# A change to a kernel

A Trainium2 kernel in Tile for eight cores. Each change is traced through the code before it is run; then its result is given, and at the end why.

## The inputs

From the reference program:

~~~python
kernel_name = 'mk_prb_d1_jaxref_r4_d640e3'
~~~

The reference program's inputs, by name, type and shape, before any split over the cores:

~~~text
L0_attn_hidden_states: bfloat16 [16, 512, 256]
L0_attn_up_w: bfloat16 [512, 256]
L0_attn_gate_w: bfloat16 [512, 256]
L0_attn_conv_w: bfloat16 [512, 4]
L0_attn_conv_b: bfloat16 [512]
L0_attn_q_w: bfloat16 [64, 512]
L0_attn_k_w: bfloat16 [64, 512]
L0_attn_g_w: bfloat16 [64, 512]
L0_attn_g_b: bfloat16 [64]
L0_attn_tau_w: bfloat16 [64, 512]
L0_attn_tau_b: bfloat16 [64]
L0_attn_ig_w1: bfloat16 [16, 512]
L0_attn_ig_w2: bfloat16 [512, 16]
L0_attn_ig_b2: bfloat16 [512]
L0_attn_residual_weight: bfloat16 [512]
L0_attn_norm_weight: bfloat16 [512]
L0_attn_down_w: bfloat16 [256, 512]
L0_ffn_w1_w: bfloat16 [1024, 256]
L0_ffn_w1_s: bfloat16 [1024]
L0_ffn_w2_w: bfloat16 [1024, 256]
L0_ffn_w2_s: bfloat16 [1024]
L0_ffn_h1_w: bfloat16 [1024, 1024]
L0_ffn_h1_s: bfloat16 [1024]
L0_ffn_h2_w: bfloat16 [1024, 1024]
L0_ffn_h2_s: bfloat16 [1024]
L0_ffn_w3_w: bfloat16 [256, 1024]
L0_ffn_w3_s: bfloat16 [256]
~~~

## The kernel

This version passes the check below. Lines that stand in the diff are not repeated here, as marked.

~~~python
import numpy as np
import ml_dtypes
from concourse import mybir
from concourse.bass import AP
BF = mybir.dt.bfloat16
F = mybir.dt.float32
U8 = mybir.dt.uint8
AF = mybir.ActivationFunctionType
OP = mybir.AluOpType
ALL8 = ("core_a", "core_b", "hbm")
def input_shard_spec():
    return {
        "L0_attn_hidden_states": (ALL8, None, None),
        "L0_ffn_w1_w": (ALL8, None),
        "L0_ffn_w2_w": (ALL8, None),
        "L0_ffn_h1_w": (ALL8, None),
        "L0_ffn_h2_w": (ALL8, None),
        "L0_ffn_w3_w": (None, ALL8),
    }
LEVELS_FINE = (16, 8, 4, 2, 1)
def _masks():
    m = np.zeros((128, 6, 32), np.uint8)
    j = np.arange(32)[:, None]
    i = np.arange(32)[None, :]
    for n, h in enumerate(LEVELS_FINE):
        ok = (j // (2 * h) == i // (2 * h)) & (j % (2 * h) < h) & (i % (2 * h) >= h)
        m[:, n, :] = np.tile(ok, (4, 1))
    m[:, 5, :] = np.tile(j == i, (4, 1))
    return m
def kernel(tc, ins, outs):
    nc = tc.nc
    V, G, S, T = nc.vector, nc.gpsimd, nc.scalar, nc.tensor
    A = lambda n: ins["L0_attn_" + n]
    W = lambda n: ins["L0_ffn_" + n]
    import contextlib
    with contextlib.ExitStack() as es:
        p = es.enter_context(tc.sbuf_pool(name="main", bufs=1))
        wk = es.enter_context(tc.sbuf_pool(name="work", bufs=2))
        pp = es.enter_context(tc.psum_pool(name="psum", bufs=1))
        def mm():
# ... lines 41 to 46 stand in the diff
        w12 = p.tile([128, 2, 256], BF, name="w12")
        upw = p.tile([128, 4, 256], BF, name="upw", tag="sh0")
        h1w = p.tile([128, 1024], BF, name="h1w", tag="sh1")
        qkgt = p.tile([128, 2, 512], BF, name="qkgt", tag="sh2")
        gatew = p.tile([128, 4, 256], BF, name="gatew", tag="sh3")
        ig1w = p.tile([16, 512], BF, name="ig1w")
        ig2w = p.tile([128, 4, 16], BF, name="ig2w")
        h2w = p.tile([128, 1024], BF, name="h2w", tag="sh4")
        w3w = p.tile([128, 2, 128], BF, name="w3w")
        downw = p.tile([128, 2, 512], BF, name="downw", tag="sh5")
        NV = 52
        vrow = p.tile([NV, 128], BF, name="vrow")
        cwb = p.tile([128, 4, 4], BF, name="cwb")
        msk = p.tile([128, 6, 32], U8, name="msk")
        off = {}
        r0 = 0
        vsrc = {}
        for nm, src, n in (("cb", A("conv_b"), 4), ("s1", W("w1_s"), 8), ("s2", W("w2_s"), 8), ("sh1", W("h1_s"), 8),
                           ("sh2", W("h2_s"), 8), ("s3", W("w3_s"), 2), ("igb", A("ig_b2"), 4),
                           ("rw", A("residual_weight"), 4), ("nw", A("norm_weight"), 4)):
            off[nm] = r0
            vsrc[nm] = (vrow[r0:r0 + n, :], src.rearrange("(t p) -> t p", p=128))
            r0 += n
        for nm in ("g_b", "tau_b"):
            off[nm] = r0
# ... lines 72 to 122 stand in the diff
        xn = p.tile([128, 8, 256], BF, name="xn", tag="sh8")
        xnT = p.tile([128, 2, 1024], BF, name="xnT")
        mA = p.tile([128, 4, 128], BF, name="mA")
        mB = p.tile([128, 8, 128], BF, name="mB", tag="sh6")
        mC = p.tile([128, 10, 128], BF, name="mC", tag="sh7")
# ... lines 128 to 133 stand in the diff
            for a in range(2):
                for c in range(4):
# ... lines 136 to 216 stand in the diff
                for kt in range(2):
                    T.matmul(ps[:], lhsT=eA[:, m, 2 * w + kt, :], rhs=xnT[:, kt, b * 512:b * 512 + 512], start=kt == 0, stop=kt == 1)
# ... lines 219 to 281 stand in the diff
                T.matmul(ps[:], lhsT=ig2T[:, t * 128:t * 128 + 128], rhs=zs[b][:], start=True, stop=True)
# ... lines 283 to 372 stand in the diff
                    sl = slice(64 * b, 64 * b + 64)
                    po = 32 * (n % 4)
                    T.matmul(ps[b][po:po + 32, o + (n // 4) * 32:o + (n // 4) * 32 + 32], lhsT=L[sl, n * 32:n * 32 + 32],
                             rhs=R[sl, n * 32:n * 32 + 32], start=True, stop=True, tile_position=(64 * b, po))
        def fine_out(ps, o, n):
# ... lines 378 to 458 stand in the diff
~~~

## The check

Each version is built for the chip and then run in the instruction-level simulator with its race detector on. The run must end, and the outputs must be finite and agree with the reference within bounds. A version can fail by a data race, a semaphore race, a deadlock, NaN or inf, wrong values, a read of memory that it has not written, or a refusal by the build. The simulator fills memory that was never written with NaN and refuses most reads of bytes that still belong to an earlier tile. Tile gives a tile its slot at its first write; tiles of one tag take their slots in the order in which the code first writes them, while other ready work may be reordered; a deadlock over slots is found when the kernel is built.

## Change 1, to the kernel above

~~~diff
--- before.py
+++ after.py
@@ -41,6 +41,8 @@
             return pp.tile([128, 512], F, tag="mm", bufs=6, name="mm")
         def tp(shape, dt):
             return pp.tile(shape, dt, tag="tp", bufs=2, name="tp")
+        EN = mybir.EngineType
+        es.enter_context(tc.manual_schedule(engines={EN.Activation, EN.DVE, EN.PE, EN.Pool, EN.SP}))
         ident = p.tile([128, 128], BF, name="ident")
         x_sb = p.tile([128, 8, 256], BF, name="x_sb")
         xv = A("hidden_states").rearrange("b (t p) d -> p b t d", p=128)
@@ -72,51 +74,53 @@
             for b in range(2):
                 vsrc[nm, b] = (vrow[r0:r0 + 1, 64 * b:64 * b + 64], A(nm).rearrange("(o k) -> o k", o=1))
             r0 += 1
-        Q = nc.sync.dma_start
+        col = lambda nm, i=0: vec[:, off[nm] + i:off[nm] + i + 1]
+        Q, Q2 = nc.sync.dma_start, nc.scalar.dma_start
         Q(out=x_sb[:, 0:4, :], in_=xv[:, 0])
-        Q(out=x_sb[:, 4:8, :], in_=xv[:, 1])
-        Q2 = nc.scalar.dma_start
         Q2(out=ident[:], in_=nc.inline_tensor(np.eye(128, dtype=ml_dtypes.bfloat16), name="identity_c")[:, :])
         Q(out=w12[:, 0], in_=W("w1_w")[:, :])
         Q2(out=w12[:, 1], in_=W("w2_w")[:, :])
         Q(out=upw[:], in_=A("up_w").rearrange("(t p) i -> p t i", p=128))
-        Q2(out=h1w[:], in_=W("h1_w")[:, :])
-        Q3 = nc.gpsimd.dma_start
-        Q3(out=cwb[:], in_=A("conv_w").rearrange("(t p) w -> p t w", p=128))
-        for q, k in ((Q, "cb"), (Q2, "s1"), (Q, "s2"), (Q2, "s3"), (Q, "sh1"), (Q2, "sh2"), (Q, "igb"), (Q2, "rw"), (Q, "nw"),
-                     (Q2, ("g_b", 0)), (Q2, ("g_b", 1)), (Q2, ("tau_b", 0)), (Q2, ("tau_b", 1))):
-            q(out=vsrc[k][0], in_=vsrc[k][1])
+        Q(out=x_sb[:, 4:8, :], in_=xv[:, 1])
         Q(out=gatew[:], in_=A("gate_w").rearrange("(t p) i -> p t i", p=128))
+        Q(out=h1w[:], in_=W("h1_w")[:, :])
+        Q(out=cwb[:], in_=A("conv_w").rearrange("(t p) w -> p t w", p=128))
+        for k in ("cb", "s1", "s2", "s3", "sh1", "sh2", "igb", "rw", "nw", ("g_b", 0), ("g_b", 1), ("tau_b", 0), ("tau_b", 1)):
+            Q(out=vsrc[k][0], in_=vsrc[k][1])
+        Q(out=h2w[:], in_=W("h2_w")[:, :])
+        Q(out=w3w[:], in_=W("w3_w").rearrange("(t p) c -> p t c", p=128))
         for n, nm in enumerate(("q_w", "k_w", "g_w", "tau_w")):
             Q(out=qkgt[64 * (n % 2):64 * (n % 2) + 64, n // 2, :], in_=A(nm)[:, :])
-        Q(out=h2w[:], in_=W("h2_w")[:, :])
-        Q(out=w3w[:], in_=W("w3_w").rearrange("(t p) c -> p t c", p=128))
         Q(out=ig1w[:], in_=A("ig_w1")[:, :])
         Q(out=ig2w[:], in_=A("ig_w2").rearrange("(t p) r -> p t r", p=128))
+        Q(out=downw[:], in_=A("down_w").rearrange("(t p) d -> p t d", p=128))
         Q(out=msk[:], in_=nc.inline_tensor(_masks(), name="level_masks_c")[:, :, :])
-        Q(out=downw[:], in_=A("down_w").rearrange("(t p) d -> p t d", p=128))
+        epsc = p.tile([128, 1], F, name="epsc")
+        V.memset(epsc[:], 1e-5)
+        warm = p.tile([128, 1], F, name="warm")
+        S.activation(warm[:], epsc[:], AF.Ln)
+        mhalf = p.tile([128, 8], F, name="mhalf")
+        V.memset(mhalf[:], -0.5)
+        lnc = p.tile([128, 1], F, name="lnc")
+        V.memset(lnc[:], float(8 * np.log(2.0)))
+        ones1 = p.tile([128, 2], BF, name="ones1")
+        V.memset(ones1[:], 1.0)
+        onesf = p.tile([128, 1], F, name="onesf")
+        V.memset(onesf[:], 1.0)
+        xT = p.tile([128, 4, 2, 516], BF, name="xT", tag="r2")
+        V.memset(xT[:, :, :, 0:4], 0.0)
         ones_bd = p.tile([128, 128], BF, name="ones_bd")
         V.memset(ones_bd[:], 0.0)
         V.memset(ones_bd[0:64, 0:64], 1.0)
         V.memset(ones_bd[64:128, 64:128], 1.0)
-        ones1 = p.tile([128, 2], BF, name="ones1")
-        V.memset(ones1[:], 1.0)
-        onesf = p.tile([128, 1], F, name="onesf")
-        V.memset(onesf[:], 1.0)
-        mhalf = p.tile([128, 8], F, name="mhalf")
-        V.memset(mhalf[:], -0.5)
-        lnc = p.tile([128, 1], F, name="lnc")
-        V.memset(lnc[:], float(8 * np.log(2.0)))
         igA = p.tile([128, 4, 32], BF, name="igA")
         V.memset(igA[:], 0.0)
         igB = p.tile([128, 4, 4, 32], BF, name="igB")
         V.memset(igB[:], 0.0)
-        xT = p.tile([128, 4, 2, 516], BF, name="xT", tag="r2")
-        V.memset(xT[:, :, :, 0:4], 0.0)
         fd = p.tile([128, 2, 4, 32], BF, name="fd")
-        V.memset(fd[:], 0.0)
         AT = p.tile([128, 2, 4, 512], BF, name="AT")
-        es.enter_context(tc.manual_schedule(engines={mybir.EngineType.Activation}))
+        G.memset(fd[:], 0.0)
+        G.memset(AT[:, :, 0, :], 0.0)
         st = p.tile([128, 8, 6], F, name="st")
         mv = p.tile([128, 8, 2], F, name="mv")
         rstd = p.tile([128, 8], F, name="rstd")
@@ -128,6 +132,13 @@
         eA = p.tile([128, 8, 4, 128], BF, name="eA", tag="r1")
         eB = p.tile([128, 8, 8, 128], BF, name="eB", tag="r0")
         eC = p.tile([128, 8, 10, 128], BF, name="eC")
+        shT = p.tile([128, 4, 2, 512], BF, name="shT")
+        sg = p.tile([128, 4, 2, 512], BF, name="sg")
+        hA = p.tile([128, 8, 1024], BF, name="hA")
+        hB = p.tile([128, 8, 1024], BF, name="hB")
+        vec = p.tile([128, NV], F, name="vec")
+        cw = p.tile([128, 4, 4], F, name="cw")
+        gbh = p.tile([128, 5], F, name="gbh")
         def transposed(src, name, idx, eng):
             out = p.tile([128, 2, 512], BF, name=name)
             ps = tp([128, 2, 4, 128], BF)
@@ -136,81 +147,50 @@
                     T.transpose(ps[:, a, c, :], idx(src, a, c), ident[:])
             eng(out[:], ps[:].rearrange("p a c d -> p a (c d)"))
             return out
-        for b in range(2):
+        def stats(b):
             for t in range(4 * b, 4 * b + 4):
                 V.bn_stats(st[:, t, :], x_sb[:, t, :])
                 V.bn_aggr(mv[:, t, :], st[:, t, :])
             sl = slice(4 * b, 4 * b + 4)
-            V.tensor_scalar(rstd[:, sl], mv[:, sl, 1], 1e-5, None, op0=OP.add)
-            G.tensor_tensor(rstd[:, sl], rstd[:, sl], mhalf[:, 0:4], op=OP.pow)
+            S.activation(rstd[:, sl], mv[:, sl, 1], AF.Ln, bias=epsc[:, 0:1])
+            S.activation(rstd[:, sl], rstd[:, sl], AF.Exp, scale=-0.5)
+        def normed(b):
             for t in range(4 * b, 4 * b + 4):
                 V.tensor_scalar(xn[:, t, :], x_sb[:, t, :], mv[:, t, 0:1], rstd[:, t:t + 1], op0=OP.subtract, op1=OP.mult)
-            if b == 0:
-                ps = tp([128, 4, 128], BF)
-                for n in range(4):
-                    T.transpose(ps[:, n, :], w12[:, n // 2, (n % 2) * 128:(n % 2) * 128 + 128], ident[:])
-                S.copy(mA[:], ps[:])
-                upT = transposed(upw, "upT", lambda s, a, c: s[:, c, a * 128:a * 128 + 128], S.copy)
+        def xnT_of(b):
             ps = tp([128, 2, 4, 128], BF)
+            for t in range(4):
+                for kt in range(2):
+                    T.transpose(ps[:, kt, t, :], xn[:, 4 * b + t, kt * 128:kt * 128 + 128], ident[:])
+            S.copy(xnT[:, 0, 512 * b:512 * b + 512], ps[:, 0].rearrange("p t c -> p (t c)"))
+            V.tensor_copy(xnT[:, 1, 512 * b:512 * b + 512], ps[:, 1].rearrange("p t c -> p (t c)"))
+        def up(t, b, ev):
+            ps = mm()
             for kt in range(2):
-                for t in range(4):
-                    T.transpose(ps[:, kt, t, :], xn[:, 4 * b + t, kt * 128:kt * 128 + 128], ident[:])
-            S.copy(xnT[:, :, 512 * b:512 * b + 512], ps[:].rearrange("p k t c -> p k (t c)"))
-            if b == 0:
-                ps = tp([128, 8, 128], BF)
-                for n in range(8):
-                    T.transpose(ps[:, n, :], h1w[:, n * 128:n * 128 + 128], ident[:])
-                S.copy(mB[:], ps[:])
-        vec = p.tile([128, NV], F, name="vec")
-        ps = tp([128, NV], BF)
-        T.transpose(ps[:], vrow[:], ident[0:NV, 0:NV])
-        V.tensor_copy(vec[:], ps[:])
-        cw = p.tile([128, 4, 4], F, name="cw")
-        V.tensor_copy(cw[:], cwb[:])
-        col = lambda nm, i=0: vec[:, off[nm] + i:off[nm] + i + 1]
-        shT = p.tile([128, 4, 2, 512], BF, name="shT")
-        convs = []
-        for t in range(4):
-            for b in range(2):
-                ps = mm()
-                for kt in range(2):
-                    T.matmul(ps[:], lhsT=upT[:, kt, t * 128:t * 128 + 128], rhs=xnT[:, kt, b * 512:b * 512 + 512], start=kt == 0, stop=kt == 1)
-                S.copy(xT[:, t, b, 4:516], ps[:])
+                T.matmul(ps[:], lhsT=upT[:, kt, t * 128:t * 128 + 128], rhs=xnT[:, kt, b * 512:b * 512 + 512], start=kt == 0, stop=kt == 1)
+            ev(xT[:, t, b, 4:516], ps[:])
+        def gate(t, b):
+            ps = mm()
+            for kt in range(2):
+                T.matmul(ps[:], lhsT=gateT[:, kt, t * 128:t * 128 + 128], rhs=xnT[:, kt, b * 512:b * 512 + 512], start=kt == 0, stop=kt == 1)
+            S.activation(sg[:, t, b, :], ps[:], AF.Silu)
+        cvs = {}
+        def conv(t):
             E = G if t == 2 else V
-            c0 = wk.tile([128, 2, 512], BF, name="c0" if t != 2 else "c0p", bufs=2 if t != 2 else 1)
+            c0 = cvs[t] = wk.tile([128, 2, 512], BF, name=f"c0_{t}", bufs=1)
             c1 = wk.tile([128, 2, 512], BF, name="c1" if t != 2 else "c1p", bufs=1)
-            for j in range(4):
-                dst = c0 if j == 0 else c1
-                E.tensor_scalar(dst[:], xT[:, t, :, 1 + j:513 + j], cw[:, t, j:j + 1], None, op0=OP.mult)
-                if j:
-                    E.tensor_tensor(c0[:], c0[:], c1[:], op=OP.add)
-            convs.append(c0)
+            if t == 2:
+                E.tensor_scalar(c0[:], xT[:, t, :, 1:513], cw[:, t, 0:1], col("cb", t), op0=OP.mult, op1=OP.add)
+            else:
+                S.activation(c0[:], xT[:, t, :, 1:513], AF.Identity, bias=col("cb", t), scale=cw[:, t, 0:1])
+            yield
+            for j in range(1, 4):
+                E.tensor_scalar(c1[:], xT[:, t, :, 1 + j:513 + j], cw[:, t, j:j + 1], None, op0=OP.mult)
+                yield
+                E.tensor_tensor(c0[:], c0[:], c1[:], op=OP.add)
+                yield
         def conv_silu(t):
-            S.activation(shT[:, t], convs[t][:], AF.Silu, bias=col("cb", t))
-        with tc.collective(replica_groups=[list(range(8))], shared_outs=[eA[:], eB[:], eC[:]], sems=3) as cc:
-            for i, (sem, e, m) in enumerate(zip(cc.sems, (eA, eB, eC), (mA, mB, mC))):
-                if i == 2:
-                    ps = tp([128, 8, 128], BF)
-                    for n in range(8):
-                        T.transpose(ps[:, n, :], h2w[:, n * 128:n * 128 + 128], ident[:])
-                    V.tensor_copy(mC[:, 0:8], ps[:])
-                    for n in range(2):
-                        V.tensor_scalar(w3w[:, n, :], w3w[:, n, :], col("s3", n), None, op0=OP.mult)
-                    ps = tp([128, 2, 128], BF)
-                    for n in range(2):
-                        T.transpose(ps[:, n, :], w3w[:, n, :], ident[:])
-                    V.tensor_copy(mC[:, 8:10], ps[:])
-                n = cc.remote_dma_broadcast_einops(e[:], m[:], remote_sem=sem, repeat="R p f g -> S p R f g")
-                cc.wait_inc(sem, n, acquire=[e[:]])
-        gateT = transposed(gatew, "gateT", lambda s, a, c: s[:, c, a * 128:a * 128 + 128], V.tensor_copy)
-        sg = p.tile([128, 4, 2, 512], BF, name="sg")
-        def gate(t):
-            for b in range(2):
-                ps = mm()
-                for kt in range(2):
-                    T.matmul(ps[:], lhsT=gateT[:, kt, t * 128:t * 128 + 128], rhs=xnT[:, kt, b * 512:b * 512 + 512], start=kt == 0, stop=kt == 1)
-                S.activation(sg[:, t, b, :], ps[:], AF.Silu)
-        hA = p.tile([128, 8, 1024], BF, name="hA")
+            S.activation(shT[:, t], cvs[t][:], AF.Silu)
         def l1(b, m):
             pa, pb = mm(), mm()
             for w, ps in ((0, pa), (1, pb)):
@@ -219,63 +199,228 @@
             sil = wk.tile([128, 512], BF, name="sil", bufs=3)
             S.activation(sil[:], pa[:], AF.Silu, scale=col("s1", m))
             V.scalar_tensor_tensor(hA[:, m, b * 512:b * 512 + 512], pb[:], col("s2", m), sil[:], op0=OP.mult, op1=OP.mult)
-        gate(0)
-        conv_silu(0)
-        gate(1)
-        l1(0, 0)
-        l1(0, 1)
-        conv_silu(1)
-        gate(2)
-        l1(0, 2)
-        l1(0, 3)
-        conv_silu(3)
-        gate(3)
-        wT = transposed(qkgt, "wT", lambda s, a, c: s[:, a, c * 128:c * 128 + 128], V.tensor_copy)
-        for m in range(4, 8):
+        def take(gen, n):
+            for _ in range(n):
+                if next(gen, 0) == 0:
+                    return
+        with tc.collective(replica_groups=[list(range(8))], shared_outs=[eA[:], eB[:], eC[:]], sems=3) as cc:
+            def share(i, e, m):
+                n = cc.remote_dma_broadcast_einops(e[:], m[:], remote_sem=cc.sems[i], repeat="R p f g -> S p R f g")
+                cc.wait_inc(cc.sems[i], n, acquire=[e[:]])
+            ps = tp([128, 4, 128], BF)
+            for n in range(4):
+                T.transpose(ps[:, n, :], w12[:, n // 2, (n % 2) * 128:(n % 2) * 128 + 128], ident[:])
+            S.copy(mA[:], ps[:])
+            share(0, eA, mA)
+            stats(0)
+            normed(0)
+            upT = transposed(upw, "upT", lambda s, a, c: s[:, c, a * 128:a * 128 + 128], S.copy)
+            xnT_of(0)
+            ps = tp([128, 8, 128], BF)
+            for n in range(8):
+                T.transpose(ps[:, n, :], h1w[:, n * 128:n * 128 + 128], ident[:])
+            S.copy(mB[:], ps[:])
+            share(1, eB, mB)
+            stats(1)
+            normed(1)
+            for t in range(4):
+                up(t, 0, S.copy)
+            gateT = transposed(gatew, "gateT", lambda s, a, c: s[:, c, a * 128:a * 128 + 128], S.copy)
+            xnT_of(1)
+            ps = tp([128, NV], BF)
+            T.transpose(ps[:], vrow[:], ident[0:NV, 0:NV])
+            V.tensor_copy(vec[:], ps[:])
+            V.tensor_copy(cw[:], cwb[:])
+            c_ = {t: conv(t) for t in range(4)}
+            up(2, 1, V.tensor_copy)
+            take(c_[2], 7)
+            up(0, 1, V.tensor_copy)
+            take(c_[0], 3)
+            up(1, 1, S.copy)
+            up(3, 1, S.copy)
+            gate(0, 0)
+            gate(1, 0)
+            take(c_[0], 2)
+            ps = tp([128, 8, 128], BF)
+            for n in range(8):
+                T.transpose(ps[:, n, :], h2w[:, n * 128:n * 128 + 128], ident[:])
+            S.copy(mC[:, 0:8], ps[:])
+            take(c_[0], 2)
+            take(c_[1], 1)
+            for n in range(2):
+                V.tensor_scalar(w3w[:, n, :], w3w[:, n, :], col("s3", n), None, op0=OP.mult)
+            gate(2, 0)
+            gate(3, 0)
+            ps = tp([128, 2, 128], BF)
+            for n in range(2):
+                T.transpose(ps[:, n, :], w3w[:, n, :], ident[:])
+            S.copy(mC[:, 8:10], ps[:])
+            take(c_[1], 2)
+            conv_silu(0)
+            share(2, eC, mC)
+        for t in range(4):
+            gate(t, 1)
+        take(c_[1], 1)
+        for m in range(8):
             l1(0, m)
-        conv_silu(2)
-        gbh = p.tile([128, 5], F, name="gbh")
+            if m < 4:
+                take(c_[1], 1)
+            if m == 3:
+                conv_silu(1)
+                take(c_[3], 1)
+            if m > 3:
+                take(c_[3], 1)
+            if m == 5:
+                wT = transposed(qkgt, "wT", lambda s, a, c: s[:, a, c * 128:c * 128 + 128], S.copy)
         V.tensor_scalar(gbh[:, 0:1], col("tau_b"), 0.5, None, op0=OP.mult)
         V.tensor_scalar(gbh[:, 1:5], vec[:, off["igb"]:off["igb"] + 4], 0.5, None, op0=OP.mult)
-        pg = {}
-        for n in (2, 3, 1, 0):
+        for m in range(8):
+            l1(1, m)
+            if m < 2:
+                take(c_[3], 1)
+            if m == 2:
+                conv_silu(3)
+            if m == 5:
+                conv_silu(2)
+            if m == 3:
+                V.tensor_copy(igB[:, :, :, 0:16], ig2w[:].unsqueeze(2).to_broadcast([128, 4, 4, 16]))
+                ps = tp([128, 4, 16], BF)
+                for c in range(4):
+                    T.transpose(ps[:, c, :], ig1w[:, c * 128:c * 128 + 128], ident[0:16, 0:16])
+                V.tensor_copy(igA[:, :, 0:16], ps[:])
+            if m == 6:
+                ig2T = p.tile([128, 512], BF, name="ig2T")
+                ps = tp([128, 4, 128], BF)
+                for c in range(4):
+                    T.transpose(ps[:, c, :], igB[:, c].rearrange("p g r -> p (g r)"), ident[:])
+                S.copy(ig2T[:], ps[:].rearrange("p c d -> p (c d)"))
+        hC = hA
+        outb = p.tile([128, 8, 256], BF, name="outb", tag="sh8")
+        acc = p.tile([128, 8, 256], F, name="acc")
+        queue = []
+        def hidden_group(src, dst, e, snm, m, t0, t1):
+            def mms():
+                ps = mm()
+                for k in range(8):
+                    T.matmul(ps[:, 0:t1 - t0], lhsT=e[:, m, k, :], rhs=src[:, k, t0:t1], start=k == 0, stop=k == 7)
+                return ps
+            return mms, lambda ps: S.activation(dst[:, m, t0:t1], ps[:, 0:t1 - t0], AF.Gelu, scale=col(snm, m))
+        def final_group(tt):
+            def mms():
+                ps = mm()
+                for k in range(8):
+                    T.matmul(ps[:, 0:256], lhsT=hC[:, k, tt * 128:tt * 128 + 128], rhs=eC[:, k, 8:10, :].rearrange("p a c -> p (a c)"), start=k == 0, stop=k == 7)
+                return ps
+            return mms, lambda ps: V.tensor_add(outb[:, tt, :], ps[:, 0:256], acc[:, tt, :])
+        for b in range(2):
+            queue += [hidden_group(hA, hB, eB, "sh1", m, 512 * b, 512 * b + 512) for m in range(8)]
+        queue += [hidden_group(hB, hC, eC, "sh2", m, 0, 512) for m in range(8)]
+        held = []
+        def ffn(n=1, hold=False):
+            for _ in range(min(n, len(queue))):
+                mms, ev = queue.pop(0)
+                ps = mms()
+                held.append((ev, ps))
+            if not hold:
+                release()
+        def release():
+            while held:
+                ev, ps = held.pop(0)
+                ev(ps)
+        tau = p.tile([128, 512], F, name="tau", tag="sh0")
+        u = p.tile([128, 512], F, name="u", tag="sh1")
+        g = p.tile([128, 512], F, name="g", tag="sh3")
+        lg = p.tile([128, 512], F, name="lg", tag="sh6")
+        gt = p.tile([128, 512], F, name="gt", tag="sh4")
+        c = p.tile([128, 512], F, name="c", tag="sh2")
+        kf = p.tile([128, 512], F, name="kf", tag="sh7")
+        nn = p.tile([128, 512], F, name="nn")
+        ksq = p.tile([128, 512], BF, name="ksq")
+        qs = p.tile([128, 512], BF, name="qs")
+        kn = p.tile([128, 512], BF, name="kn")
+        def proj(n):
             ps = mm()
-            for kt in range(4):
+            for kt in (0, 1, 3, 2):
                 for b in range(2):
                     T.matmul(ps[64 * b:64 * b + 64, :], lhsT=wT[:, n // 2, kt * 128 + (n % 2) * 64:kt * 128 + (n % 2) * 64 + 64],
-                             rhs=shT[:, kt, b, :], start=kt == 0, stop=kt == 3)
-            pg[n] = ps
-        tau = p.tile([128, 512], F, name="tau", tag="sh0")
-        u = p.tile([128, 512], F, name="u", tag="sh1")
-        V.tensor_scalar(u[:], pg[2][:], col("g_b"), None, op0=OP.add)
-        S.activation(tau[:], pg[3][:], AF.Tanh, bias=gbh[:, 0:1], scale=0.5)
+                             rhs=shT[:, kt, b, :], start=kt == 0, stop=kt == 2)
+            return ps
+        pt = proj(3)
+        S.activation(tau[:], pt[:], AF.Tanh, bias=gbh[:, 0:1], scale=0.5)
+        pg = proj(2)
+        V.tensor_scalar(u[:], pg[:], col("g_b"), None, op0=OP.add)
         V.tensor_scalar(tau[:], tau[:], 0.5, 0.5, op0=OP.mult, op1=OP.add)
-        ksq = p.tile([128, 512], BF, name="ksq")
-        S.square(ksq[:], pg[1][:])
-        kf = p.tile([128, 512], F, name="kf", tag="sh2")
-        V.tensor_copy(kf[:], pg[1][:])
-        qs = p.tile([128, 512], BF, name="qs")
-        V.tensor_scalar(qs[:], pg[0][:], 0.5 * 64 ** -0.5, None, op0=OP.mult)
-        ps = tp([128, 4, 16], BF)
-        for c in range(4):
-            T.transpose(ps[:, c, :], ig1w[:, c * 128:c * 128 + 128], ident[0:16, 0:16])
-        V.tensor_copy(igA[:, :, 0:16], ps[:])
-        V.tensor_copy(igB[:, :, :, 0:16], ig2w[:].unsqueeze(2).to_broadcast([128, 4, 4, 16]))
-        ig2T = p.tile([128, 512], BF, name="ig2T")
-        ps = tp([128, 4, 128], BF)
-        for c in range(4):
-            T.transpose(ps[:, c, :], igB[:, c].rearrange("p g r -> p (g r)"), ident[:])
-        V.tensor_copy(ig2T[:], ps[:].rearrange("p c d -> p (c d)"))
+        S.activation(g[:], pg[:], AF.Softplus, bias=col("g_b"))
+        pk = proj(1)
+        S.square(ksq[:], pk[:])
+        V.tensor_copy(kf[:], pk[:])
+        pq = proj(0)
+        V.tensor_scalar(lg[:], g[:], 2.0 ** -63, None, op0=OP.max)
+        V.tensor_mul(gt[:], g[:], tau[:])
+        V.tensor_scalar(qs[:], pq[:], 0.5 * 64 ** -0.5, None, op0=OP.mult)
+        S.activation(lg[:], lg[:], AF.Ln)
+        V.tensor_tensor_scan(c[:], onesf[:].to_broadcast([128, 512]), gt[:], 0.0, op0=OP.mult, op1=OP.add)
+        pn = tp([128, 512], F)
+        T.matmul(pn[:], lhsT=ones_bd[:], rhs=ksq[:], start=True, stop=True)
+        ffn(6, hold=True)
+        V.tensor_scalar(nn[:], pn[:], 1e-24, None, op0=OP.max)
+        S.activation(nn[:], nn[:], AF.Ln, scale=65536.0)
+        nref = p.tile([128, 3], F, name="nref")
+        cr = c[:].rearrange("p (n w) -> p n w", w=128)
+        V.tensor_scalar(nref[:], cr[:, 0:3, 127], -1.0, None, op0=OP.mult)
+        FINE = (64, 32, 16, 8, 4, 2, 1)
+        X = {}
+        xt_ = p.tile([128, 2, 512], BF, name="x_big")
+        X[256], X[128] = xt_[:, 0], xt_[:, 1]
+        dd, dpair, xpair = {}, {}, {}
+        for i in range(0, 7, 2):
+            n = min(2, 7 - i)
+            dt_ = wk.tile([128, n, 512], mybir.dt.float16, name=f"d{i}", tag=f"c0_{i // 2}", bufs=1)
+            xt_ = p.tile([128, n, 512], BF, name=f"x{i}", **({"tag": ("upT", None, "gateT", None, "wT")[i]} if i < 6 else {}))
+            for k in range(n):
+                dd[FINE[i + k]], X[FINE[i + k]] = dt_[:, k], xt_[:, k]
+            dpair[i], xpair[i] = dt_, xt_
+        def split(a, h):
+            return a.rearrange("p (n two h) -> p n two h", two=2, h=h)
+        def diff(h, E):
+            cv, dv = split(c[:], h), split(dd[h], h)
+            ref = cv[:, :, 0, h - 1:h].to_broadcast([128, 256 // h, h])
+            E.tensor_tensor(dv[:, :, 0, :], cv[:, :, 0, :], ref, op=OP.subtract)
+            E.tensor_tensor(dv[:, :, 1, :], ref, cv[:, :, 1, :], op=OP.subtract)
+        for h in (4, 2, 1, 8):
+            diff(h, G)
+        for h in (64, 32, 16):
+            diff(h, V)
+        V.tensor_tensor(lg[:], lg[:], u[:], op=OP.min)
+        V.tensor_mul(lg[:], lg[:], tau[:])
+        V.scalar_tensor_tensor(lg[:], nn[:], -0.5, lg[:], op0=OP.mult, op1=OP.add)
+        pos = lambda h, n, r: (X[h][:, 2 * h * n:2 * h * n + h], X[h][:, 2 * h * n + h:2 * h * n + 2 * h], nref[:, r:r + 1], cr[:, r, 127:128])
+        for h, n, r in ((256, 0, 1), (128, 0, 0), (128, 1, 2)):
+            k_, q_, nr, rf = pos(h, n, r)
+            o = 2 * h * n
+            S.activation(k_, c[:, o:o + h], AF.Exp, bias=nr)
+            S.activation(q_, c[:, o + h:o + 2 * h], AF.Exp, bias=rf, scale=-1.0)
+        S.activation(xpair[0][:], dpair[0][:], AF.Exp)
+        S.activation(lg[:], lg[:], AF.Exp, bias=lnc[:, 0:1])
+        V.tensor_mul(kn[:], kf[:], lg[:])
+        S.activation(X[16], dd[16], AF.Exp)
+        S.activation(xpair[4][:], dpair[4][:], AF.Exp)
+        S.activation(xpair[6][:], dpair[6][:], AF.Exp)
+        S.activation(X[8], dd[8], AF.Exp)
+        def scale_x(h):
+            xv_ = split(X[h], h)
+            V.tensor_mul(xv_[:, :, 0, :], xv_[:, :, 0, :], split(kn[:], h)[:, :, 0, :])
+            V.tensor_mul(xv_[:, :, 1, :], xv_[:, :, 1, :], split(qs[:], h)[:, :, 1, :])
         vtok = p.tile([128, 8, 512], BF, name="vtok")
+        vT = p.tile([128, 4, 2, 512], BF, name="vT", tag="vx")
         zs = []
-        for b in range(2):
+        def z_of(b):
             ps = tp([128, 512], F)
-            for g in range(4):
-                T.matmul(ps[32 * g:32 * g + 32, :], lhsT=igA[:, g, :], rhs=xT[:, g, b, 4:516], start=True, stop=True, tile_position=(0, 32 * g))
+            for g_ in range(4):
+                T.matmul(ps[32 * g_:32 * g_ + 32, :], lhsT=igA[:, g_, :], rhs=xT[:, g_, b, 4:516], start=True, stop=True, tile_position=(0, 32 * g_))
             z = wk.tile([128, 512], BF, name="z")
             V.tensor_copy(z[:], ps[:])
             zs.append(z)
-        vT = p.tile([128, 4, 2, 512], BF, name="vT", tag="vx")
         def value(t):
             for b in range(2):
                 ps = mm()
@@ -283,90 +428,37 @@
                 S.activation(vT[:, t, b, :], ps[:], AF.Tanh, bias=gbh[:, 1 + t:2 + t], scale=0.5)
             V.tensor_scalar(vT[:, t], vT[:, t], 1.0, None, op0=OP.add)
             V.tensor_mul(vT[:, t], vT[:, t], xT[:, t, :, 4:516])
-        for m in range(8):
-            l1(1, m)
-            if m % 2:
-                value(m // 2)
-        V.memset(AT[:], 0.0)
-        for b in range(2):
-            for tt in range(0, 4, 2):
-                ps = tp([128, 2, 4, 128], BF)
-                for d in range(2):
-                    for t in range(4):
-                        T.transpose(ps[:, d, t, :], vT[:, t, b, (tt + d) * 128:(tt + d) * 128 + 128], ident[:])
-                V.tensor_copy(vtok[:, 4 * b + tt:4 * b + tt + 2, :], ps[:].rearrange("p d t c -> p d (t c)"))
-        downT = p.tile([128, 4, 256], BF, name="downT")
-        ps = tp([128, 4, 2, 128], BF)
-        for c in range(4):
-            for hh in range(2):
-                T.transpose(ps[:, c, hh, :], downw[:, hh, c * 128:c * 128 + 128], ident[:])
-        for c in range(4):
-            V.tensor_scalar(downT[:, c, :], ps[:, c].rearrange("p h d -> p (h d)"), col("nw", c), None, op0=OP.mult)
-        g = p.tile([128, 512], F, name="g", tag="sh3")
-        S.activation(g[:], u[:], AF.Softplus)
-        gt = p.tile([128, 512], F, name="gt", tag="sh4")
-        V.tensor_mul(gt[:], g[:], tau[:])
-        c = p.tile([128, 512], F, name="c", tag="sh5")
-        V.tensor_tensor_scan(c[:], onesf[:].to_broadcast([128, 512]), gt[:], 0.0, op0=OP.mult, op1=OP.add)
-        lg = p.tile([128, 512], F, name="lg", tag="sh6")
-        V.tensor_scalar(lg[:], g[:], 2.0 ** -63, None, op0=OP.max)
-        S.activation(lg[:], lg[:], AF.Ln)
-        V.tensor_tensor(lg[:], lg[:], u[:], op=OP.min)
-        V.tensor_mul(lg[:], lg[:], tau[:])
-        ps = tp([128, 512], F)
-        T.matmul(ps[:], lhsT=ones_bd[:], rhs=ksq[:], start=True, stop=True)
-        nn = p.tile([128, 512], F, name="nn", tag="sh7")
-        V.tensor_scalar(nn[:], ps[:], 1e-24, None, op0=OP.max)
-        S.activation(nn[:], nn[:], AF.Ln, scale=65536.0)
-        V.scalar_tensor_tensor(lg[:], nn[:], -0.5, lg[:], op0=OP.mult, op1=OP.add)
-        S.activation(lg[:], lg[:], AF.Exp, bias=lnc[:, 0:1])
-        kn = p.tile([128, 512], BF, name="kn")
-        V.tensor_mul(kn[:], kf[:], lg[:])
-        def level(h):
-            X = wk.tile([128, 512], BF, name="X", bufs=3)
-            d = wk.tile([128, 512], F, name="d", bufs=2)
-            n = 256 // h
-            r4 = lambda a: a.rearrange("p (n two h) -> p n two h", two=2, h=h)
-            cv, dv, xv_ = r4(c[:]), r4(d[:]), r4(X[:])
-            ref = cv[:, :, 0, h - 1:h].to_broadcast([128, n, h])
-            V.tensor_sub(dv[:, :, 0, :], cv[:, :, 0, :], ref)
-            V.tensor_sub(dv[:, :, 1, :], ref, cv[:, :, 1, :])
-            S.activation(X[:], d[:], AF.Exp)
-            V.tensor_mul(xv_[:, :, 0, :], xv_[:, :, 0, :], r4(kn[:])[:, :, 0, :])
-            V.tensor_mul(xv_[:, :, 1, :], xv_[:, :, 1, :], r4(qs[:])[:, :, 1, :])
-            return X
+        def vtok_of(b, tt):
+            ps = tp([128, 2, 4, 128], BF)
+            for d in range(2):
+                for t in range(4):
+                    T.transpose(ps[:, d, t, :], vT[:, t, b, (tt + d) * 128:(tt + d) * 128 + 128], ident[:])
+            V.tensor_copy(vtok[:, 4 * b + tt:4 * b + tt + 2, :], ps[:].rearrange("p d t c -> p d (t c)"))
         def lv():
             return [tp([128, 512], F) for _ in range(2)]
-        X = level(256)
-        ps = lv()
-        for J in range(2):
+        def score256():
+            ps = lv()
+            x_ = X[256]
+            for J in range(2):
+                for b in range(2):
+                    T.matmul(ps[b][:, J * 256:J * 256 + 256], lhsT=x_[64 * b:64 * b + 64, J * 128:J * 128 + 128], rhs=x_[64 * b:64 * b + 64, 256:512], start=True, stop=True)
             for b in range(2):
-                T.matmul(ps[b][:, J * 256:J * 256 + 256], lhsT=X[64 * b:64 * b + 64, J * 128:J * 128 + 128], rhs=X[64 * b:64 * b + 64, 256:512], start=True, stop=True)
-        for b in range(2):
-            V.tensor_copy(AT[:, b, 0:2, 256:512], ps[b][:].rearrange("p (j i) -> p j i", j=2))
-        X = level(128)
-        ps = lv()
-        for n in range(2):
+                V.tensor_copy(AT[:, b, 0:2, 256:512], ps[b][:].rearrange("p (j i) -> p j i", j=2))
+        def score128():
+            ps = lv()
+            x_ = X[128]
+            for n in range(2):
+                for b in range(2):
+                    T.matmul(ps[b][:, n * 128:n * 128 + 128], lhsT=x_[64 * b:64 * b + 64, n * 256:n * 256 + 128],
+                             rhs=x_[64 * b:64 * b + 64, n * 256 + 128:n * 256 + 256], start=True, stop=True)
             for b in range(2):
-                T.matmul(ps[b][:, n * 128:n * 128 + 128], lhsT=X[64 * b:64 * b + 64, n * 256:n * 256 + 128],
-                         rhs=X[64 * b:64 * b + 64, n * 256 + 128:n * 256 + 256], start=True, stop=True)
-        for b in range(2):
-            base = AT[:, b, 0, 128:256]
-            (ps_, pn), (is_, in_) = base.ap
-            V.tensor_copy(AP(base.tensor, base.offset, [(ps_, pn), (1280, 2), (is_, in_)]), ps[b][:, 0:256].rearrange("p (j i) -> p j i", j=2))
-        ps = lv()
-        X = level(64)
-        for n in range(4):
-            for b in range(2):
-                sl = slice(64 * b, 64 * b + 64)
-                T.matmul(ps[b][0:64, n * 64:n * 64 + 64], lhsT=X[sl, n * 128:n * 128 + 64], rhs=X[sl, n * 128 + 64:n * 128 + 128], start=True, stop=True)
-        X = level(32)
-        for n in range(8):
-            for b in range(2):
-                sl = slice(64 * b, 64 * b + 64)
-                po = 64 * (n % 2)
-                T.matmul(ps[b][po:po + 32, 256 + (n // 2) * 32:256 + (n // 2) * 32 + 32], lhsT=X[sl, n * 64:n * 64 + 32],
-                         rhs=X[sl, n * 64 + 32:n * 64 + 64], start=True, stop=True, tile_position=(64 * b, po))
+                base = AT[:, b, 0, 128:256]
+                (ps_, pn_), (is_, in_) = base.ap
+                V.tensor_copy(AP(base.tensor, base.offset, [(ps_, pn_), (1280, 2), (is_, in_)]), ps[b][:, 0:256].rearrange("p (j i) -> p j i", j=2))
+        def dview(p0, p1, c0, w, b):
+            base = AT[p0:p1, b, 0, c0:c0 + w]
+            (ps_, pn_), (is_, in_) = base.ap
+            return AP(base.tensor, base.offset, [(ps_, pn_), (640, 4), (is_, in_)])
         def fine(ps, o, L, R):
             for n in range(16):
                 for b in range(2):
@@ -378,81 +470,134 @@
             for b in range(2):
                 V.copy_predicated(fd[:, b], msk[:, n:n + 1, :].to_broadcast([128, 4, 32]),
                                   ps[b][:, o:o + 128].rearrange("p (j i) -> p j i", j=4))
-        X = level(16)
-        fine(ps, 384, X, X)
-        def dview(p0, p1, c0, w, b):
-            base = AT[p0:p1, b, 0, c0:c0 + w]
-            (ps_, pn), (is_, in_) = base.ap
-            return AP(base.tensor, base.offset, [(ps_, pn), (640, 4), (is_, in_)])
-        for b in range(2):
-            V.tensor_copy(dview(0, 64, 64, 64, b), ps[b][0:64, 0:256].rearrange("p (j i) -> p j i", j=4))
-            for gq in range(2):
-                V.tensor_copy(dview(64 * gq, 64 * gq + 32, 64 * gq + 32, 32, b), ps[b][64 * gq:64 * gq + 32, 256:384].rearrange("p (j i) -> p j i", j=4))
-        fine_out(ps, 384, 0)
-        ps = lv()
-        for n, h in enumerate((8, 4, 2, 1)):
-            X = level(h)
-            fine(ps, 128 * n, X, X)
-            fine_out(ps, 128 * n, n + 1)
-        ps = lv()
-        fine(ps, 0, kn, qs)
-        fine_out(ps, 0, 5)
-        for gq in range(4):
+        def score_mid():
+            ps = lv()
+            for n in range(4):
+                for b in range(2):
+                    sl = slice(64 * b, 64 * b + 64)
+                    T.matmul(ps[b][0:64, n * 64:n * 64 + 64], lhsT=X[64][sl, n * 128:n * 128 + 64], rhs=X[64][sl, n * 128 + 64:n * 128 + 128], start=True, stop=True)
+            for n in range(8):
+                for b in range(2):
+                    sl = slice(64 * b, 64 * b + 64)
+                    po = 64 * (n % 2)
+                    T.matmul(ps[b][po:po + 32, 256 + (n // 2) * 32:256 + (n // 2) * 32 + 32], lhsT=X[32][sl, n * 64:n * 64 + 32],
+                             rhs=X[32][sl, n * 64 + 32:n * 64 + 64], start=True, stop=True, tile_position=(64 * b, po))
+            fine(ps, 384, X[16], X[16])
             for b in range(2):
-                V.tensor_copy(dview(32 * gq, 32 * gq + 32, 32 * gq, 32, b), fd[32 * gq:32 * gq + 32, b])
+                V.tensor_copy(dview(0, 64, 64, 64, b), ps[b][0:64, 0:256].rearrange("p (j i) -> p j i", j=4))
+                for gq in range(2):
+                    V.tensor_copy(dview(64 * gq, 64 * gq + 32, 64 * gq + 32, 32, b), ps[b][64 * gq:64 * gq + 32, 256:384].rearrange("p (j i) -> p j i", j=4))
+            fine_out(ps, 384, 0)
+        def score_fine():
+            ps = lv()
+            for n, h in enumerate((8, 4, 2, 1)):
+                fine(ps, 128 * n, X[h], X[h])
+            for n in range(4):
+                fine_out(ps, 128 * n, n + 1)
+        def score_diag():
+            ps = lv()
+            fine(ps, 0, kn, qs)
+            fine_out(ps, 0, 5)
+            for gq in range(4):
+                for b in range(2):
+                    V.tensor_copy(dview(32 * gq, 32 * gq + 32, 32 * gq, 32, b), fd[32 * gq:32 * gq + 32, b])
         xg = p.tile([128, 4, 2, 512], BF, name="xg", tag="vx")
-        acc = p.tile([128, 8, 256], F, name="acc")
         rms = p.tile([128, 8], F, name="rms")
-        xsqs = []
-        for b in range(2):
-            for t in range(4):
-                ps = mm()
-                for J in range(4):
-                    T.matmul(ps[:, J * 128:512], lhsT=vtok[:, 4 * b + J, t * 128:t * 128 + 128], rhs=AT[:, b, J, J * 128:512], start=J == 0, stop=J == 3)
-                og = wk.tile([128, 512], BF, name="og")
-                V.scalar_tensor_tensor(og[:], shT[:, t, b, :], col("rw", t), ps[:], op0=OP.mult, op1=OP.add)
-                V.tensor_mul(xg[:, t, b, :], og[:], sg[:, t, b, :])
-                xsq = wk.tile([128, 512], BF, name=f"xsq{t}", bufs=1)
-                V.tensor_mul(xsq[:], xg[:, t, b, :], xg[:, t, b, :])
-                xsqs.append(xsq)
+        downT = p.tile([128, 4, 256], BF, name="downT")
+        xsqs = {}
+        def down_weights():
+            ps = tp([128, 4, 2, 128], BF)
+            for c_i in range(4):
+                for hh in range(2):
+                    T.transpose(ps[:, c_i, hh, :], downw[:, hh, c_i * 128:c_i * 128 + 128], ident[:])
+            for c_i in range(4):
+                V.tensor_scalar(downT[:, c_i, :], ps[:, c_i].rearrange("p h d -> p (h d)"), col("nw", c_i), None, op0=OP.mult)
+        def attend(b, t):
+            ps = mm()
+            for J in range(4):
+                T.matmul(ps[:, J * 128:512], lhsT=vtok[:, 4 * b + J, t * 128:t * 128 + 128], rhs=AT[:, b, J, J * 128:512], start=J == 0, stop=J == 3)
+            og = wk.tile([128, 512], BF, name="og")
+            V.scalar_tensor_tensor(og[:], shT[:, t, b, :], col("rw", t), ps[:], op0=OP.mult, op1=OP.add)
+            V.tensor_mul(xg[:, t, b, :], og[:], sg[:, t, b, :])
+            xsqs[b, t] = wk.tile([128, 512], BF, name=f"xsq{t}", bufs=1)
+            V.tensor_mul(xsqs[b, t][:], xg[:, t, b, :], xg[:, t, b, :])
+        def rms_of(b):
             ps = tp([128, 4], F)
             for tt in range(4):
                 for t in range(4):
-                    T.matmul(ps[:, tt:tt + 1], lhsT=xsqs[4 * b + t][:, tt * 128:tt * 128 + 128], rhs=ones1[:, 0:1], start=t == 0, stop=t == 3)
+                    T.matmul(ps[:, tt:tt + 1], lhsT=xsqs[b, t][:, tt * 128:tt * 128 + 128], rhs=ones1[:, 0:1], start=t == 0, stop=t == 3)
             sl = slice(4 * b, 4 * b + 4)
             V.tensor_scalar(rms[:, sl], ps[:], 1.0 / 512, 1e-5, op0=OP.mult, op1=OP.add)
             G.tensor_tensor(rms[:, sl], rms[:, sl], mhalf[:, 0:4], op=OP.pow)
+        def down(b, tt):
+            ps = tp([128, 256], F)
+            for t in range(4):
+                T.matmul(ps[:], lhsT=xg[:, t, b, tt * 128:tt * 128 + 128], rhs=downT[:, t, :], start=t == 0, stop=t == 3)
+            i = 4 * b + tt
+            V.scalar_tensor_tensor(acc[:, i, :], ps[:], rms[:, i:i + 1], x_sb[:, i, :], op0=OP.mult, op1=OP.add)
+        scale_x(256)
+        scale_x(128)
+        z_of(0)
+        z_of(1)
+        release()
+        score256()
+        for h in (64, 32, 16):
+            scale_x(h)
+        ffn()
+        score128()
+        value(0)
+        ffn()
+        score_mid()
+        for h in (8, 4, 2, 1):
+            scale_x(h)
+        value(1)
+        ffn()
+        score_fine()
+        value(2)
+        ffn()
+        score_diag()
+        value(3)
+        down_weights()
+        ffn()
+        for b in range(2):
+            for tt in (0, 2):
+                vtok_of(b, tt)
+            ffn()
+        for b in range(2):
+            attend(b, 0)
+            attend(b, 1)
+            ffn()
+            attend(b, 2)
+            attend(b, 3)
+            ffn()
+            ffn()
+            rms_of(b)
+            ffn()
             for tt in range(4):
-                ps = tp([128, 256], F)
-                for t in range(4):
-                    T.matmul(ps[:], lhsT=xg[:, t, b, tt * 128:tt * 128 + 128], rhs=downT[:, t, :], start=t == 0, stop=t == 3)
-                V.scalar_tensor_tensor(acc[:, 4 * b + tt, :], ps[:], rms[:, 4 * b + tt:4 * b + tt + 1], x_sb[:, 4 * b + tt, :], op0=OP.mult, op1=OP.add)
-        hB = p.tile([128, 8, 1024], BF, name="hB")
-        outb = p.tile([128, 8, 256], BF, name="outb", tag="sh8")
+                down(b, tt)
+            ffn()
+        ffn(24)
         gath = [p.tile([128, 8, n, 256], BF, name=f"gath{i}", tag=f"r{i}") for i, n in enumerate((4, 2, 2))]
         ov = outs[0].rearrange("(r b) (t p) d -> p r b t d", p=128, b=2)
-        def hidden(src, dst, e, snm, b):
-            for m in range(8):
-                ps = mm()
-                for k in range(8):
-                    T.matmul(ps[:], lhsT=e[:, m, k, :], rhs=src[:, k, b * 512:b * 512 + 512], start=k == 0, stop=k == 7)
-                S.activation(dst[:, m, b * 512:b * 512 + 512], ps[:], AF.Gelu, scale=col(snm, m))
-        hC = hA
-        def final(b):
-            for tt in range(4 * b, 4 * b + 4):
-                ps = mm()
-                for k in range(8):
-                    T.matmul(ps[:, 0:256], lhsT=hC[:, k, tt * 128:tt * 128 + 128], rhs=eC[:, k, 8:10, :].rearrange("p a c -> p (a c)"), start=k == 0, stop=k == 7)
-                V.tensor_add(outb[:, tt, :], ps[:, 0:256], acc[:, tt, :])
-        for b in range(2):
-            hidden(hA, hB, eB, "sh1", b)
-        hidden(hB, hC, eC, "sh2", 0)
-        final(0)
-        hidden(hB, hC, eC, "sh2", 1)
-        final(1)
-        with tc.collective(replica_groups=[list(range(8))], shared_outs=[g_[:] for g_ in gath], sems=3) as cc:
-            for i, (t0, t1) in enumerate(((0, 4), (4, 6), (6, 8))):
-                n = cc.remote_dma_broadcast_einops(gath[i][:], outb[:, t0:t1, :], remote_sem=cc.sems[i], repeat="R p f g -> S p R f g")
-                cc.wait_inc(cc.sems[i], n, acquire=[gath[i][:]])
+        h2 = [hidden_group(hB, hC, eC, "sh2", m, 512 + 256 * h, 768 + 256 * h) for h in range(2) for m in range(8)]
+        fin = [final_group(tt) for tt in range(8)]
+        with tc.collective(replica_groups=[list(range(8))], shared_outs=[g_[:] for g_ in gath], sems=4) as cc:
+            def send(i, dst, t0, t1):
+                n = cc.remote_dma_broadcast_einops(dst, outb[:, t0:t1, :], remote_sem=cc.sems[i], repeat="R p f g -> S p R f g")
+                cc.wait_inc(cc.sems[i], n, acquire=[dst])
                 for tt in range(t0, t1):
-                    nc.sync.dma_start(out=ov[:, :, tt // 4, tt % 4, :], in_=gath[i][:, :, tt - t0, :])
+                    nc.sync.dma_start(out=ov[:, :, tt // 4, tt % 4, :], in_=dst[:, :, tt - t0, :])
+            def run(groups):
+                for mms, ev in groups:
+                    ev(mms())
+            run(h2[0:1])
+            run(fin[0:4])
+            send(0, gath[0][:], 0, 4)
+            run(h2[1:9])
+            run(fin[4:6])
+            send(1, gath[1][:], 4, 6)
+            run(h2[9:16])
+            run(fin[6:7])
+            send(2, gath[2][:, :, 0:1, :], 6, 7)
+            run(fin[7:8])
+            send(3, gath[2][:, :, 1:2, :], 7, 8)
~~~

### Trace

1. Hunks in order, no judgement.
 - Manual schedule now covers Activation, DVE, PE, Pool and SP.
 - Loads move to `Q`, with `ident` and `w12[:,1]` on `Q2`.
 - Constants gain `epsc` and `warm`; the `fd` memset moves to Pool, and `G.memset(AT[:, :, 0, :], 0.0)` is added.
 - `shT`, `sg`, `hA`, `hB`, `vec`, `cw`, `gbh` are declared earlier. LayerNorm uses Ln and Exp; convolution becomes generators, `c0_{t}`, bufs 1.
 - Shares of `mA`, `mB`, `mC` are interleaved with compute. FFN groups go through `queue` and `held` (tag `mm`, 6 banks).
 - `c` moves to `sh2`, `kf` to `sh7`, `nn` to its own tag. Level differences become fp16 in `c0_*`; exponentials go in `upT`, `gateT`, `wT`, `x_big`, `x6`.
 - The late `V.memset(AT[:], 0.0)` is removed. Scores become functions.
 - The final collective has four sems, with `gath[2]` sent in two halves.

2. Does SBUF still fit? Bytes per partition, 32-byte padded. Inputs and constants: ident 256, x_sb 4096, w12 1024, sh0 to sh5 12288, ig1w, ig2w, w3w, vrow, cwb, msk 2144, six small constants 192, making 20000. xT 8256, ones_bd, igA, igB, fd 2048, AT 8192, st, mv, rstd 288 bring 38784. sh8, xnT, mA 9216, sh6 and sh7 4608, r1, r0, eC 45056 bring 97664. shT, sg, hA, hB 49152, vec, cw, gbh 320, upT, gateT, wT 6144 bring 153280. ig2T 1024, acc 8192, nn, ksq, qs, kn 5120, nref 32, x_big and x6 3072, vtok, vx, downT 18432, rms 32 bring 189184. Work pool: c0 8192, c1 and c1p 4096, sil 3072, z and og 4096, xsq 4096, which is 23552. Total 212736. The Trainium skill's SBUF page leaves about 208 KiB, 212992, after the descriptor scratch. It fits, but tightly.

3. Which tags do the `x{i}` tiles take? The tuple is indexed by `i`, so i=0 gives upT, i=2 gives gateT, i=4 gives wT, and i=6 has none. Each is 2048 bytes, as before. upT is last read by `up`, gateT by `gate`, wT by `proj`; all are issued before the exponentials. The `d{i}` tiles take c0_0 to c0_3, released by the four `conv_silu` calls issued earlier. No cycle there.

4. Can the held groups starve PSUM? `ffn(6, hold=True)` takes all six `mm` slots. Prior `mm` users are `pa` and `pb` of the last `l1`, then `pt`, `pg`, `pk`, `pq`; their reads on S and V stand before the held groups. Until `release()`, the PE issues only the `z_of` matmuls, on tag `tp`. After `release()` the Gelus free the slots, and the next `ffn()` and `value(0)` use them. `lv()` takes both `tp` slots; the earlier users `pn` and the two `z` banks are read on V before `score256`. Closed.

5. Do the renamed `sh` slots deadlock? `lg` follows `mB`, `kf` follows `mC`: their sends depend on earlier transposes, copies and the scaling of `w3w`, so release does not depend on `lg` or `kf`. `c` follows `qkgt`, read by the `wT` transposes at m == 5. `outb` follows `xn`, read by `xnT_of`. Closed.

6. Are the convolution counts complete? Tap generators have 7 steps. c_[0]: 3+2+2 = 7. c_[1]: 1+2+1 then m=0..3 gives 8, the last a no-op; `conv_silu(1)` follows m=3. c_[3]: 1 at m=3, then m=4..7 gives 5, then two in the second loop gives 7, before `conv_silu(3)` at m=2. c_[2]: 7 at once. `proj` reads `shT` after all four. Closed.

7. Are the direct exponentials for 256 and 128 the same values? (256,0,1): `c[:,255]` through `cr[:,1,127]`; keys use bias -c[255], queries scale -1 and bias c[255]. (128,1,2): keys 256:384, queries 384:512, reference c[383]. These equal the old `sub` pairs.

8. `AT` is [128, 2, 4, 512], and its only memset now covers J = 0. Are J = 1, 2, 3 fully written elsewhere before `attend` reads `AT[:, b, J, J * 128:512]` on all 128 partitions?
 - `score256` writes J = 0 and 1, columns 256:512, all partitions.
 - `score128` writes from J=0 column 128 with stride 1280 = 2*512+256: J=0 columns 128:256 and J=2 columns 384:512.
 - The diagonal blocks remain: J=1 columns 128:256, J=2 columns 256:384, J=3 columns 384:512.
 - `dview` has stride 640 = 512+128, so it addresses diagonal block J at column 128*J.
 - `dview(0, 64, 64, 64, b)` writes partitions 0:64, local columns 64:128.
 - `dview(64 * gq, 64 * gq + 32, 64 * gq + 32, 32, b)` writes partitions 0:32, columns 32:64, and partitions 64:96, columns 96:128.
 - `dview(32 * gq, ..., 32 * gq, 32, b)` writes the four 32x32 diagonal squares.
 - Left over in each block: partitions 64:128 at local columns 0:64, partitions 32:64 at 0:32, partitions 96:128 at 64:96.
 For J=0 the Pool memset supplies these zeros. For J=1 the bytes `AT[64:128, b, 1, 128:192]` have no writer; the same holds at J=2 columns 256:320 and J=3 columns 384:448.

9. Could a masked writer cover them? `copy_predicated` writes only `fd` ([128, 2, 4, 32]), which reaches `AT` only as the 32-wide diagonal squares. Could the slot hold old zeros? `AT` has its own name and no shared tag. The removed `V.memset(AT[:], 0.0)` was the one line that zeroed J = 1 to 3. At `attend(0, 0)`, J=1 streams columns 128:512 over all partitions into the sum, so the unwritten lower-left entries enter the contraction on every schedule.

10. Remaining places. `h2[0:8]` completes hC columns 512:768 before `fin[4:6]`, and `h2[8:16]` completes the rest before `fin[6:8]`; `eB` reads end before `ffn(24)`, and so before `gath[0]` reuses r0. The two `gath[2]` halves are disjoint, each with its own sem.

11. Weighing: space is tight but fits, and slots and banks close. The narrowed `AT` memset leaves bytes that the value matmul reads without any write, certain on every run. The NaN fill would carry into the output, but the first thing wrong is the read of never-written bytes. The forecast is that failure, with NaN as its neighbouring symptom.

Verdict before the run: it reads memory that it has not written, or goes out of bounds (chance of passing: 4 in 100).

### Result

The version read memory that it had not written, or went out of bounds.

~~~text
concourse.bass_interp.WorkerFailure: Worker process crashed during simulation: 1 (exit code 1), 2 (exit code 1), 3 (exit code 1), 4 (exit code 1), 5 (exit code 1), 6 (exit code 1), 7 (exit code 1), 8 (exit code 1)
Worker 1 raised RuntimeError: Attempt to read data for sbuf tensor AT_175 (id: 32) accessed memory that's partially uninitialized
(The other workers' errors are in this exception's `raised`, and on stderr.)
~~~

## Trying a fix

Steps 8 and 9 found this fault. Worker 1 names `AT_175`, the tile `AT`; all eight workers crashed. A repair must supply zeros in diagonal blocks J = 1 to 3, so the early Pool memset has to cover all of `AT`.

~~~diff
--- before.py
+++ after.py
@@ -121,5 +121,5 @@
         AT = p.tile([128, 2, 4, 512], BF, name="AT")
         G.memset(fd[:], 0.0)
-        G.memset(AT[:, :, 0, :], 0.0)
+        G.memset(AT[:], 0.0)
         st = p.tile([128, 8, 6], F, name="st")
         mv = p.tile([128, 8, 2], F, name="mv")
~~~

Every byte of `AT` now has a writer before the score copies, which Tile orders after the memset, and `attend` reads zeros in the lower-left parts. The tile keeps its size, so space and slots are unchanged. The memset depends on nothing and stands before Pool's other `AT`-independent work, so it cannot close a cycle. The remaining risk is a fault later in the kernel that the crash hid, such as a wrong value from the fp16 differences. Chance of passing: 88 in 100.

The patched version passed the check.

The run confirms that the patched version passes the check; it was not run on a chip. The patch cures the fault and gives up the narrowed memset. "so the early Pool memset has to cover all of `AT`" is too strong: only the leftover parts of the diagonal blocks that step 8 lists need zeros. Columns right of them have writers, and `attend` never reads those to the left. Not all of Pool's other work comes after the memset of `AT`: `G.memset(fd[:], 0.0)` stands before it, but that too depends on nothing.

## Why change 1 failed

The rule comes from the check's statement: every byte that a matmul such as `attend`'s reads must have been written first, and bytes never written hold NaN. Before the change `V.memset(AT[:], 0.0)` kept it for all four J, whatever the score copies left out. No run on a chip is shown; if a chip reads whatever bytes lie there, the matmul contracts them into the attention sum and the output could be wrong.

The trace in hindsight. Steps 8 and 9 decided it: they listed the squares that `dview` writes, found what was left over in J = 1 to 3, and tied it to the `attend` read.

The patched version also settles the doubts over space and slots in steps 2 to 5 for the build and the simulator.

To carry over. When a whole-tile memset is narrowed, list the rectangles that the narrowed memset and each later copy write and compare them with the full range that the consuming matmul streams, for every index of the block dimension, not only the first.
